# A change to a kernel

A Trainium2 kernel in Tile for eight cores. Each change is traced through the code before it is run; then its result is given, and at the end why.

## The inputs

From the reference program:

~~~python
kernel_name = 'mk_vit_tower_postln_d1_tok_img512_r4_fbab72'
~~~

The reference program's inputs, by name, type and shape, before any split over the cores:

~~~text
x: bfloat16 [64, 84, 84, 3]
L0_tok_conv_w: bfloat16 [16, 16, 15, 128]
L0_tok_conv_b: bfloat16 [128]
L0_tok_gamma: bfloat16 [128]
L0_tok_beta: bfloat16 [128]
L0_tok_dense_w: bfloat16 [128, 128]
L0_tok_dense_b: bfloat16 [128]
L0_attn_K1_w: bfloat16 [128, 128]
L0_attn_K1_b: bfloat16 [128]
L0_attn_Q1_w: bfloat16 [128, 128]
L0_attn_K2_w: bfloat16 [128, 128]
L0_attn_K2_b: bfloat16 [128]
L0_attn_Q2_w: bfloat16 [128, 128]
L0_attn_V_w: bfloat16 [128, 128]
L0_attn_lambda_q1: bfloat16 [8, 1]
L0_attn_lambda_k1: bfloat16 [8, 1]
L0_attn_lambda_q2: bfloat16 [8, 1]
L0_attn_lambda_k2: bfloat16 [8, 1]
L0_attn_gn_w: bfloat16 [128]
L0_attn_gn_b: bfloat16 [128]
L0_attn_out_w: bfloat16 [128, 128]
L0_attn_out_b: bfloat16 [128]
L0_ffn_gfc1_w: bfloat16 [128, 128]
L0_ffn_gfc1_b: bfloat16 [128]
L0_ffn_gfc2_w: bfloat16 [8, 128]
L0_ffn_gfc2_b: bfloat16 [8]
L0_ffn_W1: bfloat16 [512, 128]
L0_ffn_b1: bfloat16 [512]
L0_ffn_W2: bfloat16 [128, 512]
L0_ffn_b2: bfloat16 [128]
L0_ffn_ln_g: bfloat16 [128]
L0_ffn_ln_b: bfloat16 [128]
L0_ffn_tv_W1: bfloat16 [8, 512, 128]
L0_ffn_tv_b1: bfloat16 [8, 512]
L0_ffn_tv_W2: bfloat16 [8, 128, 512]
L0_ffn_tv_b2: bfloat16 [8, 128]
L0_ffn_tv_ln_g: bfloat16 [8, 128]
L0_ffn_tv_ln_b: bfloat16 [8, 128]
~~~

## The kernel

This version passes the check below.

~~~python
import contextlib
import concourse.bass as bass
from concourse import mybir
from concourse.libnrt import PhysicalAddress
from concourse.replica_groups import logical_to_physical_core_id
from concourse.kernels.custom_comms.operand import get_peer_info
BF = mybir.dt.bfloat16
F32 = mybir.dt.float32
ACT = mybir.ActivationFunctionType
ALU = mybir.AluOpType
AX = mybir.AxisListType
def input_shard_spec():
    c8 = ("core_a", "core_b", "hbm")
    return {"x": (c8, None, None, None), "L0_ffn_tv_W1": (c8, None, None), "L0_ffn_tv_W2": (c8, None, None)}
def _t(h):
    return h[tuple(slice(None) for _ in h.shape)]
def _d(h, offset, dims):
    return bass.AP(_t(h).tensor, offset, [list(d) for d in dims])
def kernel(tc, ins, outs):
    nc = tc.nc
    I = lambda n: ins[n]
    out = outs[0]
    with tc.sbuf_pool(name="sb", bufs=1) as sb, tc.psum_pool(name="ps", bufs=1) as ps:
        ncnt = [0]
        def S(shape, dt, name):
            return sb.tile(shape, dt, name=name)
        def PB(bank, shape, dt, name):
            ncnt[0] += 1
            return ps.tile(shape, dt, name=f"{name}_{ncnt[0]}", offset=2048 * bank)
        def after(*ins):
            es = contextlib.ExitStack()
            for i in ins:
                es.enter_context(tc.issue_after(i.ins))
            return es
        nc.scalar.preload_act_table_set("natural_log_exp_and_others")
        xt = S([40, 5 + 18 * 252], BF, "xt")
        onesq = S([128, 512], BF, "onesq")
        nc.vector.memset(onesq[:], 1.0)
        nc.vector.memset(xt[0:8, 0:257], 0.0)
        wc = S([128, 2, 5, 384], BF, "wc")
        nc.sync.dma_start(out=xt[8:40, 2:4541], in_=_d(I("x"), 15 * 252 - 3, [[4032, 4], [21168, 8], [1, 4539]]))
        nc.sync.dma_start(out=xt[0:8, 257:4541], in_=_d(I("x"), 0, [[21168, 8], [1, 4284]]))
        wb = S([96, 5, 384], BF, "wb")
        for h in range(2):
            nc.sync.dma_start(
                out=wc[:, h, :, :],
                in_=_d(I("L0_tok_conv_w"), h * 128 * 1920, [[1920, 128], [1, 1920]]),
            )
        for a, b in [(0, 3), (3, 5)]:
            nc.sync.dma_start(out=wb[:, a:b, :], in_=_d(I("L0_tok_conv_w"), 5 * 16 * 1920 + a * 384, [[1920, 96], [1, (b - a) * 384]]))
        xq = S([40, 18, 54], BF, "xq")
        SL = {2: 0, 3: 1, 4: 2, 0: 3}
        xqc = S([40, 4, 976], BF, "xqc")
        nc.vector.memset(xqc[:, :, 972:976], 0.0)
        wrm = PB(7, [128, 512], F32, "wrm")
        for i in range(7):
            nc.tensor.matmul(wrm[:], onesq[:, 0:128], onesq[:], start=True, stop=True)
        nc.tensor.matmul(wrm[:, 0:320], onesq[:, 0:128], onesq[:, 0:320], start=True, stop=True)
        ident = S([128, 128], BF, "ident")
        nc.gpsimd.memset(ident[:], 1.0)
        nc.gpsimd.affine_select(out=ident[:], in_=ident[:], compare_op=ALU.is_equal, fill=0.0, base=0,
                                pattern=[[-1, 128]], channel_multiplier=1)
        PBASE = 56
        pm = S([128, 336], BF, "pm")
        nc.vector.memset(pm[:], 0.0)
        nc.vector.tensor_copy(
            pm[:, PBASE:PBASE + 144].rearrange("p (a b) -> p a b", a=8)[:, :, 0:16],
            ident[:].rearrange("p (a b) -> p a b", a=8),
        )
        zt = S([128, 8, 32], BF, "zt")
        qt = S([128, 2, 8, 32], BF, "qt")
        vbd = S([128, 8, 2, 4, 16], BF, "vbd")
        nc.vector.memset(zt[:], 0.0)
        nc.vector.memset(qt[:], 0.0)
        nc.vector.memset(vbd[:], 0.0)
        zer = S([128, 128], BF, "zer")
        nc.vector.memset(zer[:], 0.0)
        cbc = S([128, 1], BF, "cbc")
        nc.gpsimd.dma_start(out=cbc[:], in_=_d(I("L0_tok_conv_b"), 0, [[1, 128], [1, 1]]))
        vec = S([8, 128], BF, "vec")
        vecs = ["L0_tok_dense_b", "L0_attn_out_b", "L0_tok_conv_b", "L0_tok_gamma", "L0_tok_beta",
                "L0_attn_gn_w", "L0_attn_gn_b", "L0_ffn_gfc1_b"]
        gl = []
        def G(f, *a, **k):
            with after(*gl):
                gl[:] = [f(*a, **k)]
            return gl[0]
        for i, n in enumerate(vecs[0:2]):
            G(nc.gpsimd.dma_start, out=vec[i:i + 1, :], in_=_d(I(n), 0, [[128, 1], [1, 128]]))
        wn = S([128, 8, 128], BF, "wn")
        wnames = ["L0_attn_Q1_w", "L0_attn_Q2_w", "L0_attn_K1_w", "L0_attn_K2_w", "L0_attn_V_w", "L0_attn_out_w", "L0_ffn_gfc1_w"]
        dw = S([128, 128], BF, "dw")
        nc.sync.dma_start(out=dw[:], in_=_t(I("L0_tok_dense_w")))
        for i, n in enumerate(wnames):
            nc.sync.dma_start(out=wn[:, i, :], in_=_t(I(n)))
        nc.sync.dma_start(out=wn[0:8, 7, :], in_=_t(I("L0_ffn_gfc2_w")))
        w1n = S([128, 2, 4, 128], BF, "w1n")
        w2n = S([128, 2, 512], BF, "w2n")
        nc.sync.dma_start(out=w1n[:, 0, :, :], in_=_d(I("L0_ffn_tv_W1"), 0, [[512, 128], [1, 512]]))
        nc.sync.dma_start(out=w2n[:, 0, :], in_=_d(I("L0_ffn_tv_W2"), 0, [[512, 128], [1, 512]]))
        nc.sync.dma_start(out=w1n[:, 1, :, :], in_=_d(I("L0_ffn_W1"), 0, [[512, 128], [1, 512]]))
        nc.sync.dma_start(out=w2n[:, 1, :], in_=_t(I("L0_ffn_W2")))
        cen = S([128, 128], BF, "cen")
        tvb1 = S([128, 512], BF, "tvb1")
        tvb2 = S([9, 128], BF, "tvb2")
        tvb2c = S([128, 128], BF, "tvb2c")
        lnt = S([9, 2, 128], BF, "lnt")
        nc.sync.dma_start(out=tvb2[0:8, :], in_=_t(I("L0_ffn_tv_b2")))
        nc.sync.dma_start(out=tvb2[8:9, :], in_=_d(I("L0_ffn_b2"), 0, [[128, 1], [1, 128]]))
        for i, (a, b) in enumerate([("L0_ffn_tv_ln_g", "L0_ffn_ln_g"), ("L0_ffn_tv_ln_b", "L0_ffn_ln_b")]):
            nc.sync.dma_start(out=lnt[0:8, i, :], in_=_t(I(a)))
            nc.sync.dma_start(out=lnt[8:9, i, :], in_=_d(I(b), 0, [[128, 1], [1, 128]]))
        hones = S([128, 64], BF, "hones")
        gmat = S([128, 128], BF, "gmat")
        gx = S([128, 25, 8], BF, "gx")
        coef = S([9, 2, 128], BF, "coef")
        xb = xt[:].ap[0][0]
        nc.vector.tensor_copy(xq[:], bass.AP(xt[:].tensor, 2 + 48, [[xb, 40], [252, 18], [1, 54]]))
        for j in (0, 3, 4, 2):
            d_ = xqc[:, SL[j], 0:972].rearrange("p (c r x) -> p c r x", c=3, r=18)
            s_ = bass.AP(xt[:].tensor, 2 + 48 * j, [[xb, 40], [1, 3], [252, 18], [3, 18]])
            if j == 0:
                nc.vector.tensor_copy(d_, s_)
                dv_p = nc.vector.memset(d_[:, :, :, 0:1], 0.0)
            elif j == 2:
                for c in (2, 1, 0):
                    d1, s1 = d_[:, c], bass.AP(s_.tensor, s_.offset + c, [[xb, 40], [252, 18], [3, 18]])
                    if c:
                        G(nc.gpsimd.tensor_copy, d1, s1)
                    else:
                        with after(dv_p):
                            dv_j = nc.vector.tensor_copy(d1, s1)
            else:
                nc.scalar.activation(d_, s_, ACT.Copy)
        for i, n in enumerate(vecs):
            if i > 1:
                G(nc.gpsimd.dma_start, out=vec[i:i + 1, :], in_=_d(I(n), 0, [[128, 1], [1, 128]]))
        G(nc.gpsimd.tensor_scalar_add, cen[:], ident[:], -1.0 / 128.0)
        lamr = S([128, 4], BF, "lamr")
        for i, n in enumerate(["L0_attn_lambda_q1", "L0_attn_lambda_q2", "L0_attn_lambda_k1", "L0_attn_lambda_k2"]):
            G(nc.gpsimd.dma_start, out=lamr[:, i:i + 1], in_=_d(I(n), 0, [[1, 8], [0, 16], [1, 1]]))
        gb2c = S([8, 1], BF, "gb2c")
        gb2r = S([128, 8], BF, "gb2r")
        G(nc.gpsimd.dma_start, out=gb2r[:], in_=_d(I("L0_ffn_gfc2_b"), 0, [[0, 128], [1, 8]]))
        G(nc.gpsimd.dma_start, out=gb2c[:], in_=_d(I("L0_ffn_gfc2_b"), 0, [[1, 8], [1, 1]]))
        lmul = S([128, 2], F32, "lmul")
        G(nc.gpsimd.tensor_mul, lmul[:], lamr[:, 0:2], lamr[:, 2:4])
        sel = S([16, 4, 128], BF, "sel")
        G(nc.gpsimd.memset, sel[:], 0.0)
        G(nc.gpsimd.tensor_scalar_mul, sel[:].rearrange("r g (a k) -> r g a k", a=4)[:, :, :, 0:25],
                                    bass.AP(ident[:].tensor, 0, [[ident[:].ap[0][0], 16], [1, 4], [4, 4], [0, 25]]), -1.0)
        nc.vector.memset(tvb1[:], 0.0)
        nc.vector.memset(tvb2c[:], 0.0)
        cst = S([128, 128], BF, "cst")
        nc.vector.memset(cst[:], 0.0)
        nc.sync.dma_start(out=tvb1[0:8, :], in_=_t(I("L0_ffn_tv_b1")))
        nc.sync.dma_start(out=tvb1[8:9, :], in_=_d(I("L0_ffn_b1"), 0, [[512, 1], [1, 512]]))
        R0, GR = [-1, 10, 6], [7, 7, 4]
        xka = S([128, 5, 200], BF, "xka")
        xkb = S([128, 4, 200], BF, "xkb")
        xp = PB(0, [128, 2, 1024], BF, "xp")
        def xtr(j, t):
            g, c = divmod(t, 3)
            r, n = R0[g] + 1, GR[g]
            m = 18 * n
            if j == 1:
                src = bass.AP(xq[:].tensor, r * 54 + c, [[xq[:].ap[0][0], 40], [3, m]])
            else:
                m = 128
                k = c * 324 + r * 18
                src = xqc[:, SL[j], k:k + 128]
            bk, tt = (0, t) if t < 5 else (1, t - 5)
            return nc.tensor.transpose(xp[0:m, bk, tt * 200 + j * 40:tt * 200 + j * 40 + 40], src, ident[0:40, 0:40])
        SH = [(0, 0), (0, -1), (0, 1), (-1, 0), (1, 0)]
        fp = [PB(4 + g, [128, 384], F32, "fp") for g in range(3)]
        we = [S([128, 384], BF, f"we{g}") for g in range(3)]
        M = [128, 128, 72]
        P0 = [0, 8, 5]
        WS = [wc[:, 0], wc[:, 1], wb[:]]
        pe_x = []
        def fold(g, i0, i1):
            k = 96 if g == 2 else 128
            for i in range(i0, i1):
                a, b = SH[i]
                off = PBASE + (R0[g] - P0[g] - a) * 18 - 1 - b
                pe_x[:] = [nc.tensor.matmul(fp[g][0:M[g], :], pm[0:k, off:off + M[g]], WS[g][:, i, :], start=(i == 0), stop=(i == 4))]
        for j in (1, 3, 0, 2, 4):
            with after(*pe_x):
                for t in range(9):
                    x_ = xtr(j, t)
            pe_x[:] = [x_]
        dv_xk = nc.vector.tensor_copy(xka[0:126, 0:5, :], xp[0:126, 0, 0:1000].rearrange("p (t c) -> p t c", t=5))
        nc.scalar.activation(xkb[0:126, 0:1, :], xp[0:126, 1, 0:200].rearrange("p (t c) -> p t c", t=1), ACT.Copy)
        nc.scalar.activation(xkb[0:72, 1:4, :], xp[0:72, 1, 200:800].rearrange("p (t c) -> p t c", t=3), ACT.Copy)
        with after(dv_j):
            wcq = S([128, 3, 256], BF, "wcq")
            nc.vector.memset(wcq[:, 1:3], 0.0)
            nc.vector.memset(hones[:], 0.0)
            for a in range(4):
                nc.vector.memset(hones[32 * a:32 * a + 25, 16 * a:16 * a + 16], 1.0)
            nc.vector.memset(gmat[:], 0.0)
            for g in range(4):
                nc.vector.memset(gmat[32 * g:32 * g + 32, 32 * g:32 * g + 32], 1.0)
        for g in range(3):
            with after(*pe_x):
                fold(g, 0, 5)
            if g == 1:
                dv_w1 = nc.vector.tensor_copy(we[g][0:M[g]], fp[g][0:M[g]])
            else:
                nc.scalar.activation(we[g][0:M[g]], fp[g][0:M[g]], ACT.Copy)
        with after(dv_w1):
            nc.vector.memset(gx[:], 1.0)
            for i, (ce, cb) in enumerate([(0.030029296875, 0.76171875), (0.03 - 0.030029296875, 0.76 - 0.76171875)]):
                nc.vector.memset(coef[:, i], ce)
            at0 = S([128, 2, 2, 4, 32], BF, "at0")
            nc.vector.memset(at0[:], 0.0)
        pq = []
        def P(f, *a, **k):
            with after(*pq):
                pq[:] = [f(*a, **k)]
            return pq[0]
        MM, TR = nc.tensor.matmul, nc.tensor.transpose
        cp = PB(3, [128, 512], F32, "cp")
        yp = PB(7, [128, 200], F32, "yp")
        wp = PB(2, [128, 8, 128], BF, "wp")
        wpk = PB(1, [128, 2, 128], BF, "wpk")
        wqk = S([128, 2, 8, 2, 16], BF, "wqk")
        def wqk_copy(u):
            nc.vector.tensor_copy(wqk[:, u].rearrange("p h m d -> p m h d"), (wp, wpk)[u][:, 0:2, :].rearrange("p m (h d) -> p m h d", h=8))
        for t in range(9):
            g, c = divmod(t, 3)
            K = 18 * GR[g]
            xk = xka[0:K, t, :] if t < 5 else xkb[0:K, t - 5, :]
            P(MM, yp[:], we[g][0:K, c * 128:c * 128 + 128], xk, start=(t == 0), stop=(t == 8))
            if t == 5:
                for i in range(2):
                    P(TR, wp[:, i, :], wn[:, i, :], ident[:])
                wqk_copy(0)
        yb = S([128, 8, 25], BF, "yb")
        ypv = yp[:].rearrange("p (j i b) -> p b i j", j=5, i=5)
        ybv = yb[:].rearrange("p b (i j) -> p b i j", i=5)
        dv_y = nc.vector.tensor_add(ybv, ypv, bass.AP(cbc[:].tensor, 0, [[cbc[:].ap[0][0], 128], [0, 8], [0, 5], [0, 5]]))
        P(MM, cp[:, 484:492], vec[:], ident[0:8, 0:8], start=True, stop=True)
        colb = S([128, 8], BF, "colb")
        ac_c = nc.scalar.activation(colb[:], cp[:, 484:492], ACT.Copy)
        cf = S([128, 8], F32, "cf")
        with after(dv_y):
            dv_z = nc.vector.tensor_copy(cf[:], cp[:, 484:492])
        for i in range(2):
            P(TR, wpk[:, i, :], wn[:, 2 + i, :], ident[:])
        dwp = PB(0, [128, 128], BF, "dwp")
        P(TR, dwp[:], dw[:], ident[:])
        with after(dv_z):
            wqk_copy(1)
        dwT = S([128, 128], BF, "dwT")
        with after(ac_c):
            ac_c = nc.scalar.activation(dwT[:], dwp[:], ACT.Copy)
        yc = PB(4, [128, 200], F32, "yc")
        P(MM, yc[:], cen[:], yb[:].rearrange("p b s -> p (b s)"), start=True, stop=True)
        P(MM, cp[:, 482:483], dw[:], colb[:, 4:5], start=True, stop=True)
        zb = S([128, 1], F32, "zb")
        nc.vector.tensor_add(zb[:], cp[:, 482:483], cf[:, 0:1])
        zbb = S([128, 1], BF, "zbb")
        dq = [nc.vector.tensor_copy(zbb[:], zb[:])]
        aq = []
        def D(f, *a, **k):
            with after(*dq):
                dq[:] = [f(*a, **k)]
            return dq[0]
        def A(*a, **k):
            with after(*aq):
                aq[:] = [nc.scalar.activation(*a, **k)]
            return aq[0]
        sq = S([128, 200], BF, "sq")
        with after(ac_c):
            A(sq[:], yc[:], ACT.Square)
        wcp = PB(1, [128, 512], F32, "wcp")
        P(MM, wcp[:], dwT[:], wqk[:].rearrange("p u h m d -> p (u h m d)"), start=True, stop=True)
        D(nc.vector.tensor_scalar_mul, wcq[:, 0], wcp[:, 0:256], cf[:, 3:4])
        wk_ = wcp[:, 256:512].rearrange("p (h m d) -> p m h d", h=8, m=2)
        wo_ = wcq[:].ap[0][0]
        D(nc.vector.tensor_scalar_mul, bass.AP(wcq[:].tensor, 256, [[wo_, 128], [272, 2], [32, 8], [1, 16]]), wk_, cf[:, 3:4])
        vp = PB(5, [128, 200], F32, "vp")
        P(MM, vp[:], onesq[:, 0:128], sq[:], start=True, stop=True)
        wd = S([128, 128], BF, "wd")
        A(wd[:], dw[:], ACT.Copy, scale=cf[:, 3:4])
        rs1 = S([128, 200], F32, "rs1")
        w_ = wqk[:].rearrange("p u h m d -> p (u h m d)")
        for g in range(2):
            P(MM, cp[:, 480 + g:481 + g], w_[:, g * 128:g * 128 + 128], zbb[:], start=True, stop=True)
        HS = [slice(0, 100), slice(100, 200)]
        yn = S([128, 200], BF, "yn")
        for T in (1, 0):
            A(rs1[:, HS[T]], vp[:, HS[T]], ACT.Ln, bias=1e-3, scale=1.0 / 128.0)
        for T in (1, 0):
            A(rs1[:, HS[T]], rs1[:, HS[T]], ACT.Exp, scale=-0.5)
            D(nc.vector.tensor_mul, yn[:, HS[T]], yc[:, HS[T]], rs1[:, HS[T]])
        qkc = S([128, 2], F32, "qkc")
        D(nc.vector.tensor_copy, qkc[:], cp[:, 480:482])
        for i in (4, 5):
            P(TR, wp[:, i, :], wn[:, i, :], ident[:])
        wrest = S([128, 392], BF, "wrest")
        A(wrest[:, 0:256], wp[:, 4:6, :].rearrange("p i d -> p (i d)"), ACT.Copy)
        wv, wo, wg1, wg2 = wrest[:, 0:128], wrest[:, 128:256], wrest[:, 256:384], wrest[:, 384:392]
        for i, (ce, cb) in enumerate([(0.030029296875, 0.76171875), (0.03 - 0.030029296875, 0.76 - 0.76171875)]):
            nc.gpsimd.affine_select(out=coef[:, i], in_=coef[:, i], compare_op=ALU.is_ge, fill=cb, base=7,
                                    pattern=[[0, 128]], channel_multiplier=-1)
        wown = [S([128, 4, 128], BF, f"wown{u}") for u in range(2)]
        wbase = S([128, 8, 128], BF, "wbase")
        wall = [S([128, 8, 4, 128], BF, f"wall{u}") for u in range(2)]
        def share(u):
            with tc.collective(replica_groups=[list(range(8))], shared_outs=[wall[u][:]], sems=1) as cc:
                (recv,) = cc.sems
                inc = cc.remote_dma_broadcast_einops(wall[u][:].rearrange("p e w d -> p e (w d)"), wown[u][:].rearrange("p w d -> p (w d)"),
                                                     remote_sem=recv, repeat="R p f -> S p R f")
                cc.wait_inc(recv, inc, acquire=[wall[u][:]])
        def fw_transpose(u, w, bank):
            tw = PB(bank, [128, 4, 128], F32 if w else BF, "tw")
            for ft in range(4):
                if w == 0:
                    P(TR, tw[:, ft, :], w1n[:, u, ft, :], ident[:])
                else:
                    P(MM, tw[:, ft, :], w2n[:, u, :].rearrange("p (f t) -> p t f", t=4)[:, ft, :], cen[:], start=True, stop=True)
            return tw
        for h in range(2):
            tw = PB(6 + h, [128, 2, 128], BF, "tw")
            for i in range(2):
                P(TR, tw[:, i, :], w1n[:, 0, 2 * h + i, :], ident[:])
            if h:
                D(nc.vector.tensor_copy, wown[0][:, 2:4], tw[:])
            else:
                A(wown[0][:, 0:2], tw[:], ACT.Copy)
        share(0)
        q0 = PB(2, [128, 500], F32, "q0")
        qk = {1: [PB(g, [128, 3, 100], F32, "qk1")[:] for g in range(2)],
              0: [t.rearrange("p (u s) -> p u s", u=3) for t in (cp[:, 0:300], q0[:, 0:300])]}
        for T in (1, 0):
            for g in range(2):
                for u in range(3):
                    P(MM, qk[T][g][:, u, :], wcq[:, u, g * 128:g * 128 + 128], yn[:, HS[T]], start=True, stop=True)
        zp = q0[:, 300:500]
        P(MM, zp, wd[:], yn[:], start=True, stop=True)
        def q_evac(T, g):
            o_, i_ = qt[:, g, 4 * T:4 * T + 4, 0:25], qk[T][g][:, 0, :].rearrange("p (b s) -> p b s", b=4)
            if g == 0:
                D(nc.vector.tensor_add, o_, i_, bass.AP(qkc[:].tensor, 0, [[qkc[:].ap[0][0], 128], [0, 4], [0, 25]]))
            else:
                A(o_, i_, ACT.Identity, bias=qkc[:, 1:2])
        kbd = [S([128, 2, 200], BF, f"kbd{g}") for g in range(2)]
        def k_evac(T, g):
            o_, i_ = kbd[g][:, :, HS[T]], qk[T][g][:, 1:3, :]
            if g == 0:
                D(nc.vector.tensor_copy, o_, i_)
            else:
                A(o_, i_, ACT.Copy)
        for g in range(2):
            q_evac(1, g)
            k_evac(1, g)
        A(zt[:, :, 0:25], zp.rearrange("p (b s) -> p b s", b=8), ACT.Identity, bias=zb[:, 0:1])
        for g in range(2):
            q_evac(0, g)
            k_evac(0, g)
        sp = [PB(4 + 2 * h, [128, 2, 512], F32, "sp") for h in range(2)]
        def scores(T, a0, a1):
            for i4 in range(4):
                b = T * 4 + i4
                for hg in range(2):
                    for a in range(a0, a1):
                        o_ = sp[a // 2][32 * i4:32 * i4 + 32, a % 2, T * 100 + hg * 50:T * 100 + hg * 50 + 50]
                        P(MM, o_, qt[32 * a:32 * a + 32, hg, b, :], kbd[hg][32 * a:32 * a + 32, :, b * 25:b * 25 + 25],
                          start=True, stop=True, tile_position=(32 * a, 32 * i4))
        st1 = PB(0, [128, 4, 4, 25], F32, "st1")
        def scores_t(hg):
            for m in range(2):
                for i4 in range(4):
                    b = 4 + i4
                    for a in range(4):
                        e = slice(32 * a, 32 * a + 32)
                        P(MM, st1[32 * a:32 * a + 25, hg * 2 + m, i4, :], kbd[hg][e, m, b * 25:b * 25 + 25],
                          qt[e, hg, b, 0:25], start=False, stop=False, tile_position=(32 * a, 32 * a))
        c2 = S([128, 1], BF, "c2")
        sv = [[t[:, :, T * 100:T * 100 + 100].rearrange("p a (g k) -> p a g k", k=25) for t in sp] for T in range(2)]
        mx0 = S([128, 4, 4, 1], F32, "mx0")
        mx1 = S([128, 16], BF, "mx1")
        mx1v = mx1[:].rearrange("p (a g) -> p a g", a=4)
        mxT = S([16, 128], BF, "mxT")
        e0 = S([128, 4, 4, 25], F32, "e0")
        att = [S([128, 2, 2, 4, 32], BF, "att0"), S([128, 2, 2, 4, 25], BF, "att1")]
        AH = [slice(0, 2), slice(2, 4)]
        scores(1, 0, 4)
        P(MM, st1[:].rearrange("p g i q -> p (g i q)"), zer[:], onesq[:, 0:400], start=True, stop=False)
        for h in range(2):
            D(nc.vector.tensor_reduce, out=mx1v[:, AH[h]], in_=sv[1][h], op=ALU.max, axis=AX.X)
        lexp = S([128, 2], F32, "lexp")
        A(lexp[:], lmul[:], ACT.Exp)
        lneg = S([128, 1], F32, "lneg")
        nc.gpsimd.tensor_sub(lneg[:], lexp[:, 1:2], lexp[:, 0:1])
        nc.gpsimd.tensor_scalar_add(lneg[:], lneg[:], -0.2)
        vps = PB(1, [128, 8, 2, 16], F32, "vps")
        for b in range(8):
            for a in range(4):
                P(MM, vps[32 * a:32 * a + 32, b], zt[:, b, :], wv.rearrange("p (g a d) -> p a g d", g=2, a=4)[:, a], start=True, stop=True)
        for a in range(4):
            e = slice(32 * a, 32 * a + 32)
            A(vbd[e, :, :, a, :], vps[e], ACT.Copy)
        scores(0, 0, 2)
        D(nc.vector.tensor_reduce, out=mx0[:, 0:2, :, 0], in_=sv[0][0], op=ALU.max, axis=AX.X)
        scores(0, 2, 4)
        D(nc.vector.tensor_reduce, out=mx0[:, 2:4, :, 0], in_=sv[0][1], op=ALU.max, axis=AX.X)
        mt = cp[0:16, 320:448]
        P(MM, mt, mx1[:], ident[:], start=True, stop=True)
        D(nc.vector.tensor_copy, mxT[:], mt)
        scores_t(0)
        scores_t(1)
        at0v = at0[:, :, :, :, 0:25].rearrange("p g m a k -> p a (g m) k")
        for h, t in zip(AH, sv[0]):
            D(nc.vector.tensor_sub, e0[:, h], t, mx0[:, h].to_broadcast([128, 2, 4, 25]))
            A(at0v[:, h], e0[:, h], ACT.Exp, scale=0.25)
        for g4 in range(4):
            P(MM, st1[:, g4], sel[:, g4, :], mxT[:].rearrange("p (i q) -> p i q", i=4)[:, :, 0:25], start=False, stop=(g4 == 3))
        A(att[1][:].rearrange("p g m i q -> p (g m i q)"), st1[:].rearrange("p g i q -> p (g i q)"), ACT.Exp, scale=0.25)
        tw = PB(2, [128, 2, 128], F32, "tw")
        for i in range(2):
            P(MM, tw[:, i, :], w2n[:, 0, :].rearrange("p (f t) -> p t f", t=4)[:, i, :], cen[:], start=True, stop=True)
        A(wown[1][:, 0:2], tw[:], ACT.Copy)
        P(MM, cp[:, 316:317], wo, colb[:, 6:7], start=True, stop=True)
        D(nc.vector.scalar_tensor_tensor, c2[:], cp[:, 316:317], cf[:, 1:2], zb[:], op0=ALU.add, op1=ALU.add)
        att0v = att[0][:].rearrange("p g m i q -> p (g m) (i q)")
        for h in range(2):
            tp = PB(6 + h, [128, 2, 128], BF, "tp")
            for q in range(2):
                P(TR, tp[:, q, :], at0[:].rearrange("p g m a k -> p (g m) (a k)")[:, 2 * h + q, :], ident[:])
            D(nc.vector.tensor_copy, att0v[:, 2 * h:2 * h + 2], tp[:])
        gb2f = S([8, 1], F32, "gb2f")
        nc.gpsimd.tensor_copy(gb2f[:], gb2c[:])
        tvm = S([9, 2], F32, "tvm")
        D(nc.vector.tensor_reduce, out=tvm[:, 0:1], in_=tvb2[:], op=ALU.add, axis=AX.X)
        nc.gpsimd.tensor_scalar_mul(tvm[:, 1:2], tvm[:, 0:1], 1.0 / 128.0)
        nc.gpsimd.tensor_scalar_sub(tvb2c[0:9], tvb2[:], tvm[:, 1:2])
        o = S([128, 8, 25], F32, "o")
        st = S([128, 2, 8], BF, "st")
        ops = {}
        for T in (1, 0):
            atv = att[T][:]
            op = PB([5, 4][T], [128, 2, 2, 4, 32], F32, f"op{T}")
            ops[T] = op
            for hg in range(2):
                h = slice(64 * hg, 64 * hg + 64)
                if True:
                    P(MM, op[h, 1, :, :, 0:25], hones[:], atv[:, hg, :, :, 0:25], start=True, stop=True)
            for hg in range(2):
                h = slice(64 * hg, 64 * hg + 64)
                for i4 in range(4):
                    pe_o = P(MM, op[h, 0, :, i4, 0:25], vbd[:, T * 4 + i4, hg].rearrange("p a d -> p (a d)"),
                                            atv[:, hg, :, i4, 0:25], start=True, stop=True)
        tw = PB(0, [128, 2, 128], F32, "tw")
        for i in range(2):
            pe_o = P(MM, tw[:, i, :], w2n[:, 0, :].rearrange("p (f t) -> p t f", t=4)[:, 2 + i, :], cen[:], start=True, stop=True)
        osq = S([128, 8, 25], F32, "osq")
        rS = [S([128, 2, 4, 25], F32, f"rS{T}") for T in range(2)]
        ow = [S([128, 2, 4, 25], F32, f"ow{T}") for T in range(2)]
        im = [slice(0, 4), slice(4, 8)]
        for T in (1, 0):
            A(rS[T][:], ops[T][:, 1, :, :, 0:25], ACT.Ln)
            A(rS[T][:], rS[T][:], ACT.Exp, scale=-1.0)
        A(wown[1][:, 2:4], tw[:], ACT.Copy)
        share(1)
        def owm(T):
            D(nc.vector.tensor_mul, ow[T][:], ops[T][:, 0, :, :, 0:25], rS[T][:])
        def odiff(T):
            D(nc.vector.scalar_tensor_tensor, o[:, im[T]], ow[T][:, 1], lneg[:, 0:1], ow[T][:, 0], op0=ALU.mult, op1=ALU.add)
        def sums(k, T):
            with nc.allow_low_precision("matmul operand"):
                D(nc.vector.tensor_reduce, out=st[:, k, im[T]], in_=[o, osq][k][:, im[T]], op=ALU.add, axis=AX.X)
        wdC = S([128, 128], BF, "wdC")
        wosC = S([128, 128], BF, "wosC")
        owm(1)
        with after(pe_o):
            nc.tensor.matmul(cp[0:1, 320:448], c2[:], cen[:], start=True, stop=True)
            nc.tensor.matmul(cp[:, 0:128], dwT[:], cen[:], start=True, stop=True)
            nc.tensor.matmul(cp[:, 128:256], wn[:, 5, :], cen[:], start=True, stop=True)
        with after(pe_o):
            wp2 = PB(2, [128, 136], BF, "wp2")
            nc.tensor.transpose(wp2[:, 0:128], wn[:, 6, :], ident[:])
            nc.tensor.transpose(wp2[:, 128:136], wn[0:8, 7, :], ident[0:8, 0:8])
            lp = PB(7, [128, 256], F32, "lp")
            for i in range(2):
                pe_lp = nc.tensor.matmul(lp[:], coef[:, i], lnt[:].rearrange("p a b -> p (a b)"), start=(i == 0), stop=(i == 1))
        lng = S([128, 2, 128], F32, "lng")
        A(wosC[:], cp[:, 128:256], ACT.Copy, scale=cf[:, 5:6])
        odiff(1)
        A(osq[:, im[1]], o[:, im[1]], ACT.Square)
        owm(0)
        sums(0, 1)
        A(cst[0:1, :], cp[0:1, 320:448], ACT.Copy)
        odiff(0)
        A(osq[:, im[0]], o[:, im[0]], ACT.Square)
        sums(1, 1)
        sums(0, 0)
        sums(1, 0)
        with after(pe_lp):
            twb = [fw_transpose(1, 0, 0)]
        def hv(ap, T):
            return ap.rearrange("p (s b) -> p s b", b=8)[:, :, im[T]]
        gp = [PB(5 - T, [128, 2, 4, 1], F32, "gp") for T in range(2)]
        gv = S([128, 8], F32, "gv")
        grs = S([128, 8, 1], F32, "grs")
        oc = S([128, 8, 25], F32, "oc")
        on = S([128, 25, 8], BF, "on")
        def g_sum(T):
            P(MM, gp[T][:, :, :, 0], gmat[:], st[:, :, im[T]], start=True, stop=True)
        def g_var(T):
            A(gv[:, im[T]], gp[T][:, 0, :, 0], ACT.Square, scale=1.0 / 800.0)
            D(nc.vector.scalar_tensor_tensor, gv[:, im[T]], gp[T][:, 1, :, 0], 1.0 / 800.0, gv[:, im[T]], op0=ALU.mult, op1=ALU.subtract)
        def g_cen(T):
            D(nc.vector.scalar_tensor_tensor, oc[:, im[T]], gp[T][:, 0].to_broadcast([128, 4, 25]), -1.0 / 800.0, o[:, im[T]], op0=ALU.mult, op1=ALU.add)
        def g_ln(T):
            A(grs[:, im[T], 0], gv[:, im[T]], ACT.Ln, bias=1e-5)
        def g_exp(T):
            A(grs[:, im[T]], grs[:, im[T]], ACT.Exp, scale=-0.5)
        def g_on(T):
            D(nc.vector.tensor_mul, on[:, :, im[T]].rearrange("p s b -> p b s"), oc[:, im[T]], grs[:, im[T]].to_broadcast([128, 4, 25]))
        hx = S([128, 25, 8], BF, "hx")
        hxf = hx[:].rearrange("p s b -> p (s b)")
        s2 = S([128, 2, 100], BF, "s2")
        rb = S([128, 2, 100], BF, "rb")
        r2 = S([128, 2, 100], F32, "r2")
        ghm = S([128, 2, 100], F32, "ghm")
        ghr = S([128, 2, 100], F32, "ghr")
        ghs = S([128, 8], BF, "ghs")
        rp, v2, gh = [None] * 2, [None] * 2, [None] * 2
        warm_t = []
        def warm(n):
            if not warm_t:
                warm_t.append(PB(2, [128, 128], F32, "w"))
            for _ in range(n):
                P(MM, warm_t[0][:], onesq[:, 0:128], onesq[:, 0:128], start=True, stop=True)
        def r_base(T):
            rp[T] = PB([3, 6][T], [128, 100], F32, "rp")
            P(MM, rp[T][:], cst[:], onesq[:, 0:100], start=True, stop=False)
            P(MM, rp[T][:], wdC[:], yn[:, HS[T]].rearrange("p (b s) -> p s b", b=4), start=False, stop=False)
        def r_on(T):
            P(MM, rp[T][:], wosC[:], on[:, :, im[T]], start=False, stop=True)
        def r_sq(T):
            A(s2[:, T], rp[T][:], ACT.Square)
        def r_copy(T):
            D(nc.vector.tensor_copy, rb[:, T], rp[T][:])
        def r_var(T):
            v2[T] = PB([4, 5][T], [128, 100], F32, "v2")
            P(MM, v2[T][:], onesq[:, 0:128], s2[:, T], start=True, stop=True)
        def r_ln(T):
            A(r2[:, T], v2[T][:], ACT.Ln, bias=1e-5, scale=1.0 / 128.0)
        def r_exp(T):
            A(r2[:, T], r2[:, T], ACT.Exp, scale=-0.5)
        def gate1(T):
            gh[T] = PB([0, 7][T], [128, 100], F32, "gh")
            P(MM, gh[T][:], wg1, rb[:, T], start=True, stop=True)
        def gate_m(T):
            D(nc.vector.tensor_mul, ghm[:, T], gh[T][:], r2[:, T])
        def hx_m(T):
            v = lambda a: a.rearrange("p (s b) -> p s b", b=4)
            D(nc.vector.tensor_mul, hx[:, :, im[T]], v(rp[T][:]), v(r2[:, T]))
        def gate_r(T):
            A(ghr[:, T], ghm[:, T], ACT.Relu, bias=cf[:, 7:8])
        def gate_s(T):
            with nc.allow_low_precision("matmul operand"):
                D(nc.vector.tensor_reduce, out=ghs[:, im[T]], in_=ghr[:, T].rearrange("p (s b) -> p b s", b=4), op=ALU.add, axis=AX.X)
        A(lng[:].rearrange("p a b -> p (a b)"), lp[:], ACT.Copy)
        g_sum(1)
        g_var(1)
        A(wdC[:], cp[:, 0:128], ACT.Copy, scale=cf[:, 3:4])
        g_cen(1)
        g_ln(1)
        g_sum(0)
        g_var(0)
        g_exp(1)
        A(wrest[:, 256:392], wp2[:], ACT.Copy)
        twb.append(fw_transpose(1, 1, 1))
        g_cen(0)
        g_on(1)
        g_ln(0)
        g_exp(0)
        r_base(1)
        r_base(0)
        r_on(1)
        D(nc.vector.tensor_copy, wbase[:, 0:2], twb[0][:, 0:2])
        g_on(0)
        r_sq(1)
        A(wbase[:, 2:4], twb[0][:, 2:4], ACT.Copy)
        r_copy(1)
        r_on(0)
        r_var(1)
        gate1(1)
        D(nc.vector.tensor_copy, wbase[:, 4:6], twb[1][:, 0:2])
        r_sq(0)
        r_ln(1)
        r_copy(0)
        r_var(0)
        warm(4)
        D(nc.vector.tensor_copy, wbase[:, 6:8], twb[1][:, 2:4])
        gate1(0)
        r_exp(1)
        r_ln(0)
        r_exp(0)
        gate_m(1)
        hx_m(1)
        gate_m(0)
        gate_r(1)
        gate_r(0)
        hx_m(0)
        gate_s(1)
        gate_s(0)
        G = S([128, 8, 8], BF, "G")
        xg = S([128, 8, 25, 8], BF, "xg")
        def gscale(dst, src, e0=0, e1=8):
            n = e1 - e0
            s_ = bass.AP(src.tensor, src.offset, [[src.ap[0][0], 128], [0, n], [8, 25], [1, 8]])
            g_ = bass.AP(G[:].tensor, 8 * e0, [[G[:].ap[0][0], 128], [8, n], [0, 25], [1, 8]])
            return nc.vector.tensor_mul(dst[:, e0:e1], s_, g_)
        gq = PB(6, [128, 8, 8], F32, "gq")
        FB = [0, 5, 4, 1]
        pe_f = [None]
        fps = []
        def fbase(ft):
            fps.append(PB(FB[ft], [128, 200], F32, f"f1{ft}"))
            P(MM, fps[ft][:], wbase[:, ft, :], hxf, start=True, stop=False)
        warm(7)
        fbase(0)
        fbase(1)
        for b in (4, 5, 6, 7, 0, 1, 2, 3):
            pe_gq = P(MM, gq[:, b, :], bass.AP(ghs[:].tensor, b, [[ghs[:].ap[0][0], 128], [0, 128]]), wg2, start=True, stop=True)
        fbase(2)
        fbase(3)
        gq2 = PB(7, [8, 8], F32, "gq2")
        pe_gq = P(MM, gq2[:], wg2, ghs[:], start=True, stop=True)
        gb = bass.AP(gb2r[:].tensor, 0, [[gb2r[:].ap[0][0], 128], [1, 8], [0, 8]])
        nc.vector.scalar_tensor_tensor(G[:], gq[:].rearrange("p b e -> p e b"), 1.0 / 25.0, gb, op0=ALU.mult, op1=ALU.add)
        for e0, e1 in [(0, 1), (1, 3), (3, 8)]:
            dv_x = gscale(xg[:], hx[:], e0, e1)
        gqb = bass.AP(gq2[:].tensor, gq2[:].offset, [[gq2[:].ap[0][0], 8], [0, 25], [1, 8]])
        nc.scalar.activation(gx[0:8], gqb, ACT.Identity, bias=gb2f[:, 0:1], scale=1.0 / 25.0)
        gxf = gx[:].rearrange("p s b -> p (s b)")
        H = [(0, 128), (128, 200)]
        hl = [S([128, 128], F32, f"hl{u}") for u in range(2)]
        mine = [S([128, 128], BF, "mine0"), S([72, 128], BF, "mine1")]
        hr = S([128, 4, 200], BF, "hr")
        hg_ = [S([128, 8, 25, 8], BF, f"hg{ft}") for ft in range(4)]
        def f1e(ft, e0, e1):
            for e in range(e0, e1):
                pe_f[0] = nc.tensor.matmul(fps[ft][:], wall[0][:, e, ft, :], xg[:, e].rearrange("p s b -> p (s b)"), start=False, stop=(e == 7))
        def f1(ft, e0):
            f1e(ft, e0, 8)
            nc.scalar.activation(hr[:, ft, :], fps[ft][:], ACT.Relu)
            src = hr[:, ft, :]
            for e0 in ([0, 4] if ft == 3 else [0]):
                gscale(hg_[ft][:], src, e0, e0 + 4 if ft == 3 else 8)
        fo = [PB(2, [128, 128], F32, "fo0"), None]
        foT = PB(3, [128, 72], F32, "foT")
        def f2(u, ft, e0=0, e1=8):
            h = slice(*H[u])
            def mm(tok, w, **kw):
                if u == 0:
                    return nc.tensor.matmul(fo[0][:], tok, w, **kw)
                return nc.tensor.matmul(foT[:], w, tok, **kw)
            if ft < 0:
                mm(hxf[:, h], cen[:], start=True, stop=False)
                return
            if e0 == 0:
                mm(hr[:, ft, h], wbase[:, 4 + ft, :], start=False, stop=False)
            for e in range(e0, e1):
                if u == 0 and ft == 3 and e == 0:
                    nc.tensor.matmul(fo[1][:], rT[:], ident[:], start=True, stop=True)
                if ft == 3 and e == 0:
                    mm(gxf[:, h], tvb2c[:], start=False, stop=False)
                pe_f[0] = mm(hg_[ft][:, e].rearrange("p s b -> p (s b)")[:, h], wall[1][:, e, ft, :], start=False, stop=(ft == 3 and e == 7))
        with after(pe_gq):
            for u in (1, 0):
                f2(u, -1)
        fo[1] = PB(7, [72, 128], F32, "fo1")
        def f1b(ft):
            pe_f[0] = nc.tensor.matmul(fps[ft][:], tvb1[:].rearrange("p (f t) -> p t f", t=4)[:, ft, :], gxf, start=False, stop=False)
        f1e(0, 0, 1)
        f1e(1, 0, 1)
        with after(pe_f[0]):
            f1b(0)
            f1b(1)
        for ft in range(2):
            with after(pe_f[0]):
                f1e(ft, 1, 3)
        with after(pe_f[0]):
            f1b(2)
            f1b(3)
        with after(pe_f[0]):
            hqp = PB(6, [128, 2, 128], F32, "hqp")
            for u in range(2):
                n = H[u][1] - H[u][0]
                pe_f[0] = nc.tensor.matmul(hqp[0:n, u, :], hxf[:, slice(*H[u])], ident[:], start=True, stop=True)
        for u in range(2):
            n = H[u][1] - H[u][0]
            with after(dv_x):
                nc.vector.tensor_add(hl[u][0:n], hqp[0:n, u, :], lng[0:n, 1, :])
        for ft, e0 in [(0, 3), (1, 3), (2, 0), (3, 0)]:
            with after(pe_f[0]):
                f1(ft, e0)
        rT = S([128, 72], BF, "rT")
        for u, ft in [(1, 0), (0, 0), (1, 1), (0, 1), (1, 2)]:
            f2(u, ft)
        f2(0, 2, 0, 2)
        with after(pe_f[0]):
            f2(1, 3)
        nc.scalar.activation(rT[:], foT[:], ACT.Copy)
        with after(pe_f[0]):
            f2(0, 2, 2)
        f2(0, 3)
        def rstd(varap, name):
            r = S([varap.shape[0], 1], F32, name)
            nc.scalar.activation(r[:], varap, ACT.Ln, bias=1e-5)
            nc.scalar.activation(r[:], r[:], ACT.Exp, scale=-0.5)
            return r
        SP_ = [(0, 16), (16, 9)]
        N = [128, 72]
        r3 = [S([N[u], 1], F32, f"r3{u}") for u in range(2)]
        t1 = [S([N[u], 128], F32, f"t1{u}") for u in range(2)]
        t2 = [S([N[u], 128], F32, f"t2{u}") for u in range(2)]
        s6 = [S([N[u], 6], F32, f"s6{u}") for u in range(2)]
        mv = [S([N[u], 2], F32, f"mv{u}") for u in range(2)]
        last = []
        def dv(f, *a, **k):
            with after(*last):
                last[:] = [f(*a, **k)]
        def sq3(u):
            s3 = S([N[u], 128], F32, f"s3{u}")
            nc.scalar.activation(s3[:], fo[u][:], ACT.Square, accum_out=r3[u][:])
            nc.scalar.activation(r3[u][:], r3[u][:], ACT.Ln, bias=1e-5, scale=1.0 / 128.0)
            nc.scalar.activation(r3[u][:], r3[u][:], ACT.Exp, scale=-0.5)
        def gain(u):
            dv(nc.vector.tensor_mul, t1[u][:], fo[u][:], lng[0:N[u], 0, :])
        def resid(u):
            dv(nc.vector.scalar_tensor_tensor, t2[u][:], t1[u][:], r3[u][:, 0:1], hl[u][0:N[u]], op0=ALU.mult, op1=ALU.add)
        def bn(u):
            dv(nc.vector.bn_stats, s6[u][:], t2[u][:])
        def aggr(u):
            dv(nc.vector.bn_aggr, mv[u][:], s6[u][:])
        def fin(u):
            r = rstd(mv[u][:, 1:2], f"r4{u}")
            dv(nc.vector.tensor_scalar, mine[u][:], t2[u][:], mv[u][:, 0:1], r[:, 0:1], op0=ALU.subtract, op1=ALU.mult)
        sq3(1)
        gain(1)
        resid(1)
        sq3(0)
        for f, u in [(gain, 0), (bn, 1), (resid, 0), (aggr, 1), (bn, 0), (aggr, 0), (fin, 1), (fin, 0)]:
            f(u)
        for u in (1, 0):
            s0, n = SP_[u]
            [nc.scalar, nc.sync][u].dma_start(out=_d(out, s0 * 128, [[128, n], [3200, 8], [1, 128]]), in_=mine[u][:])
        land = tc.dram_tile([1600, 128], BF, name="land")
        ld = land[:]
        rest = [bass.AP(ld.tensor, ld.offset + 25600 + s0 * 128, [[3200, 56], [1, n * 128]]) for s0, n in SP_]
        with tc.collective(replica_groups=[list(range(8))], shared_outs=[ld], sems=2) as cc:
            for arm in tc.SwitchCoreId([mybir.EngineType.Pool, mybir.EngineType.SP], n=256):
                rank = arm.logical % 8
                base = arm.logical - rank
                addr = [PhysicalAddress.from_phys(logical_to_physical_core_id(base + r, arm.node_id_4), arm.node_id_4) for r in range(8)]
                to = get_peer_info(arm.pa, addr[0])
                for u in (1, 0):
                    s0, n = SP_[u]
                    if rank:
                        dst = bass.AP(ld.tensor, ld.offset + rank * 25600 + s0 * 128, [[128, n], [3200, 8], [1, 128]])
                        cc.remote_dma(dst, mine[u][:], remote_sem=cc.sems[u], pid=to.peer_pid,
                                      routing_id=to.peer_routing_id, dma_engine_mask=to.peer_dma_mask)
                if rank == 0:
                    cc.wait_entry_barrier(synchronizes=[ld])
                    inc = sum(get_peer_info(p, addr[0]).peer_dma_mask.bit_count() for p in addr[1:])
                    for u in (1, 0):
                        s0, n = SP_[u]
                        cc.wait_inc(cc.sems[u], inc, acquire=[rest[u]])
                        nc.sync.dma_start(out=_d(out, 25600 + s0 * 128, [[3200, 56], [1, n * 128]]), in_=rest[u])
~~~

## The check

Each version is built for the chip and then run in the instruction-level simulator with its race detector on. The run must end, and the outputs must be finite and agree with the reference within bounds. A version can fail by a data race, a semaphore race, a deadlock, NaN or inf, wrong values, a read of memory that it has not written, or a refusal by the build. The simulator fills memory that was never written with NaN and refuses most reads of bytes that still belong to an earlier tile. Tile gives a tile its slot at its first write; tiles of one tag take their slots in the order in which the code first writes them, while other ready work may be reordered; a deadlock over slots is found when the kernel is built.

## Change 1, to the kernel above

~~~diff
--- before.py
+++ after.py
@@ -11,7 +11,7 @@
 AX = mybir.AxisListType
 def input_shard_spec():
     c8 = ("core_a", "core_b", "hbm")
-    return {"x": (c8, None, None, None), "L0_ffn_tv_W1": (c8, None, None), "L0_ffn_tv_W2": (c8, None, None)}
+    return {"x": (c8, None, None, None), "L0_ffn_tv_W1": (c8, None, None), "L0_ffn_tv_W2": (c8, None, None), "L0_ffn_tv_b1": (c8, None)}
 def _t(h):
     return h[tuple(slice(None) for _ in h.shape)]
 def _d(h, offset, dims):
@@ -101,7 +101,8 @@
         nc.sync.dma_start(out=w1n[:, 1, :, :], in_=_d(I("L0_ffn_W1"), 0, [[512, 128], [1, 512]]))
         nc.sync.dma_start(out=w2n[:, 1, :], in_=_t(I("L0_ffn_W2")))
         cen = S([128, 128], BF, "cen")
-        tvb1 = S([128, 512], BF, "tvb1")
+        b1s = S([128, 2, 4], BF, "b1s")
+        w1d = S([128, 2, 4, 128], BF, "w1d")
         tvb2 = S([9, 128], BF, "tvb2")
         tvb2c = S([128, 128], BF, "tvb2c")
         lnt = S([9, 2, 128], BF, "lnt")
@@ -149,12 +150,11 @@
         G(nc.gpsimd.memset, sel[:], 0.0)
         G(nc.gpsimd.tensor_scalar_mul, sel[:].rearrange("r g (a k) -> r g a k", a=4)[:, :, :, 0:25],
                                     bass.AP(ident[:].tensor, 0, [[ident[:].ap[0][0], 16], [1, 4], [4, 4], [0, 25]]), -1.0)
-        nc.vector.memset(tvb1[:], 0.0)
         nc.vector.memset(tvb2c[:], 0.0)
         cst = S([128, 128], BF, "cst")
         nc.vector.memset(cst[:], 0.0)
-        nc.sync.dma_start(out=tvb1[0:8, :], in_=_t(I("L0_ffn_tv_b1")))
-        nc.sync.dma_start(out=tvb1[8:9, :], in_=_d(I("L0_ffn_b1"), 0, [[512, 1], [1, 512]]))
+        nc.sync.dma_start(out=b1s[:, 0, :], in_=_d(I("L0_ffn_tv_b1"), 0, [[4, 128], [1, 4]]))
+        nc.sync.dma_start(out=b1s[:, 1, :], in_=_d(I("L0_ffn_b1"), 0, [[4, 128], [1, 4]]))
         R0, GR = [-1, 10, 6], [7, 7, 4]
         xka = S([128, 5, 200], BF, "xka")
         xkb = S([128, 4, 200], BF, "xkb")
@@ -318,19 +318,10 @@
             tw = PB(bank, [128, 4, 128], F32 if w else BF, "tw")
             for ft in range(4):
                 if w == 0:
-                    P(TR, tw[:, ft, :], w1n[:, u, ft, :], ident[:])
+                    P(TR, tw[:, ft, :], w1d[:, u, ft, :], ident[:])
                 else:
                     P(MM, tw[:, ft, :], w2n[:, u, :].rearrange("p (f t) -> p t f", t=4)[:, ft, :], cen[:], start=True, stop=True)
             return tw
-        for h in range(2):
-            tw = PB(6 + h, [128, 2, 128], BF, "tw")
-            for i in range(2):
-                P(TR, tw[:, i, :], w1n[:, 0, 2 * h + i, :], ident[:])
-            if h:
-                D(nc.vector.tensor_copy, wown[0][:, 2:4], tw[:])
-            else:
-                A(wown[0][:, 0:2], tw[:], ACT.Copy)
-        share(0)
         q0 = PB(2, [128, 500], F32, "q0")
         qk = {1: [PB(g, [128, 3, 100], F32, "qk1")[:] for g in range(2)],
               0: [t.rearrange("p (u s) -> p u s", u=3) for t in (cp[:, 0:300], q0[:, 0:300])]}
@@ -394,8 +385,11 @@
         lexp = S([128, 2], F32, "lexp")
         A(lexp[:], lmul[:], ACT.Exp)
         lneg = S([128, 1], F32, "lneg")
-        nc.gpsimd.tensor_sub(lneg[:], lexp[:, 1:2], lexp[:, 0:1])
-        nc.gpsimd.tensor_scalar_add(lneg[:], lneg[:], -0.2)
+        G(nc.gpsimd.tensor_sub, lneg[:], lexp[:, 1:2], lexp[:, 0:1])
+        G(nc.gpsimd.tensor_scalar_add, lneg[:], lneg[:], -0.2)
+        for u in range(2):
+            G(nc.gpsimd.tensor_sub, w1d[:, u], w1n[:, u], w1n[:, u, :, 127:128].to_broadcast([128, 4, 128]))
+            G(nc.gpsimd.tensor_copy, w1d[:, u, :, 127], b1s[:, u, :])
         vps = PB(1, [128, 8, 2, 16], F32, "vps")
         for b in range(8):
             for a in range(4):
@@ -419,10 +413,9 @@
         for g4 in range(4):
             P(MM, st1[:, g4], sel[:, g4, :], mxT[:].rearrange("p (i q) -> p i q", i=4)[:, :, 0:25], start=False, stop=(g4 == 3))
         A(att[1][:].rearrange("p g m i q -> p (g m i q)"), st1[:].rearrange("p g i q -> p (g i q)"), ACT.Exp, scale=0.25)
-        tw = PB(2, [128, 2, 128], F32, "tw")
-        for i in range(2):
-            P(MM, tw[:, i, :], w2n[:, 0, :].rearrange("p (f t) -> p t f", t=4)[:, i, :], cen[:], start=True, stop=True)
-        A(wown[1][:, 0:2], tw[:], ACT.Copy)
+        tw = fw_transpose(0, 1, 2)
+        A(wown[1][:], tw[:], ACT.Copy)
+        share(1)
         P(MM, cp[:, 316:317], wo, colb[:, 6:7], start=True, stop=True)
         D(nc.vector.scalar_tensor_tensor, c2[:], cp[:, 316:317], cf[:, 1:2], zb[:], op0=ALU.add, op1=ALU.add)
         att0v = att[0][:].rearrange("p g m i q -> p (g m) (i q)")
@@ -453,9 +446,6 @@
                 for i4 in range(4):
                     pe_o = P(MM, op[h, 0, :, i4, 0:25], vbd[:, T * 4 + i4, hg].rearrange("p a d -> p (a d)"),
                                             atv[:, hg, :, i4, 0:25], start=True, stop=True)
-        tw = PB(0, [128, 2, 128], F32, "tw")
-        for i in range(2):
-            pe_o = P(MM, tw[:, i, :], w2n[:, 0, :].rearrange("p (f t) -> p t f", t=4)[:, 2 + i, :], cen[:], start=True, stop=True)
         osq = S([128, 8, 25], F32, "osq")
         rS = [S([128, 2, 4, 25], F32, f"rS{T}") for T in range(2)]
         ow = [S([128, 2, 4, 25], F32, f"ow{T}") for T in range(2)]
@@ -463,8 +453,6 @@
         for T in (1, 0):
             A(rS[T][:], ops[T][:, 1, :, :, 0:25], ACT.Ln)
             A(rS[T][:], rS[T][:], ACT.Exp, scale=-1.0)
-        A(wown[1][:, 2:4], tw[:], ACT.Copy)
-        share(1)
         def owm(T):
             D(nc.vector.tensor_mul, ow[T][:], ops[T][:, 0, :, :, 0:25], rS[T][:])
         def odiff(T):
@@ -478,8 +466,12 @@
         with after(pe_o):
             nc.tensor.matmul(cp[0:1, 320:448], c2[:], cen[:], start=True, stop=True)
             nc.tensor.matmul(cp[:, 0:128], dwT[:], cen[:], start=True, stop=True)
-            nc.tensor.matmul(cp[:, 128:256], wn[:, 5, :], cen[:], start=True, stop=True)
-        with after(pe_o):
+            pe_o = nc.tensor.matmul(cp[:, 128:256], wn[:, 5, :], cen[:], start=True, stop=True)
+        pq[:] = [pe_o]
+        tw1 = fw_transpose(0, 0, 0)
+        A(wown[0][:], tw1[:], ACT.Copy)
+        share(0)
+        with after(*pq):
             wp2 = PB(2, [128, 136], BF, "wp2")
             nc.tensor.transpose(wp2[:, 0:128], wn[:, 6, :], ident[:])
             nc.tensor.transpose(wp2[:, 128:136], wn[0:8, 7, :], ident[0:8, 0:8])
@@ -487,7 +479,6 @@
             for i in range(2):
                 pe_lp = nc.tensor.matmul(lp[:], coef[:, i], lnt[:].rearrange("p a b -> p (a b)"), start=(i == 0), stop=(i == 1))
         lng = S([128, 2, 128], F32, "lng")
-        A(wosC[:], cp[:, 128:256], ACT.Copy, scale=cf[:, 5:6])
         odiff(1)
         A(osq[:, im[1]], o[:, im[1]], ACT.Square)
         owm(0)
@@ -498,8 +489,6 @@
         sums(1, 1)
         sums(0, 0)
         sums(1, 0)
-        with after(pe_lp):
-            twb = [fw_transpose(1, 0, 0)]
         def hv(ap, T):
             return ap.rearrange("p (s b) -> p s b", b=8)[:, :, im[T]]
         gp = [PB(5 - T, [128, 2, 4, 1], F32, "gp") for T in range(2)]
@@ -521,6 +510,9 @@
         def g_on(T):
             D(nc.vector.tensor_mul, on[:, :, im[T]].rearrange("p s b -> p b s"), oc[:, im[T]], grs[:, im[T]].to_broadcast([128, 4, 25]))
         hx = S([128, 25, 8], BF, "hx")
+        G(nc.gpsimd.memset, hx[:], 1.0)
+        hr0 = S([128, 25, 8], BF, "hr0")
+        hr0f = hr0[:].rearrange("p s b -> p (s b)")
         hxf = hx[:].rearrange("p s b -> p (s b)")
         s2 = S([128, 2, 100], BF, "s2")
         rb = S([128, 2, 100], BF, "rb")
@@ -557,16 +549,18 @@
             P(MM, gh[T][:], wg1, rb[:, T], start=True, stop=True)
         def gate_m(T):
             D(nc.vector.tensor_mul, ghm[:, T], gh[T][:], r2[:, T])
-        def hx_m(T):
+        def hx_m(T, dst=hx, n=127):
             v = lambda a: a.rearrange("p (s b) -> p s b", b=4)
-            D(nc.vector.tensor_mul, hx[:, :, im[T]], v(rp[T][:]), v(r2[:, T]))
+            D(nc.vector.tensor_mul, dst[0:n, :, im[T]], v(rp[T][0:n]), v(r2[0:n, T]))
         def gate_r(T):
             A(ghr[:, T], ghm[:, T], ACT.Relu, bias=cf[:, 7:8])
         def gate_s(T):
             with nc.allow_low_precision("matmul operand"):
                 D(nc.vector.tensor_reduce, out=ghs[:, im[T]], in_=ghr[:, T].rearrange("p (s b) -> p b s", b=4), op=ALU.add, axis=AX.X)
-        A(lng[:].rearrange("p a b -> p (a b)"), lp[:], ACT.Copy)
+        A(wosC[:], cp[:, 128:256], ACT.Copy, scale=cf[:, 5:6])
+        pq[:] = [pe_lp]
         g_sum(1)
+        twb = [fw_transpose(1, 0, 0)]
         g_var(1)
         A(wdC[:], cp[:, 0:128], ACT.Copy, scale=cf[:, 3:4])
         g_cen(1)
@@ -580,6 +574,7 @@
         g_on(1)
         g_ln(0)
         g_exp(0)
+        A(lng[:].rearrange("p a b -> p (a b)"), lp[:], ACT.Copy)
         r_base(1)
         r_base(0)
         r_on(1)
@@ -610,6 +605,8 @@
         hx_m(0)
         gate_s(1)
         gate_s(0)
+        hx_m(1, hr0, 128)
+        hx_m(0, hr0, 128)
         G = S([128, 8, 8], BF, "G")
         xg = S([128, 8, 25, 8], BF, "xg")
         def gscale(dst, src, e0=0, e1=8):
@@ -663,7 +660,7 @@
                     return nc.tensor.matmul(fo[0][:], tok, w, **kw)
                 return nc.tensor.matmul(foT[:], w, tok, **kw)
             if ft < 0:
-                mm(hxf[:, h], cen[:], start=True, stop=False)
+                mm(hr0f[:, h], cen[:], start=True, stop=False)
                 return
             if e0 == 0:
                 mm(hr[:, ft, h], wbase[:, 4 + ft, :], start=False, stop=False)
@@ -677,29 +674,19 @@
             for u in (1, 0):
                 f2(u, -1)
         fo[1] = PB(7, [72, 128], F32, "fo1")
-        def f1b(ft):
-            pe_f[0] = nc.tensor.matmul(fps[ft][:], tvb1[:].rearrange("p (f t) -> p t f", t=4)[:, ft, :], gxf, start=False, stop=False)
-        f1e(0, 0, 1)
-        f1e(1, 0, 1)
-        with after(pe_f[0]):
-            f1b(0)
-            f1b(1)
-        for ft in range(2):
-            with after(pe_f[0]):
-                f1e(ft, 1, 3)
-        with after(pe_f[0]):
-            f1b(2)
-            f1b(3)
+        for ft, e0, e1 in [(0, 0, 1), (1, 0, 1), (0, 1, 3), (1, 1, 3), (2, 0, 1)]:
+            with after(pe_f[0] or pe_gq):
+                f1e(ft, e0, e1)
         with after(pe_f[0]):
             hqp = PB(6, [128, 2, 128], F32, "hqp")
             for u in range(2):
                 n = H[u][1] - H[u][0]
-                pe_f[0] = nc.tensor.matmul(hqp[0:n, u, :], hxf[:, slice(*H[u])], ident[:], start=True, stop=True)
+                pe_f[0] = nc.tensor.matmul(hqp[0:n, u, :], hr0f[:, slice(*H[u])], ident[:], start=True, stop=True)
         for u in range(2):
             n = H[u][1] - H[u][0]
             with after(dv_x):
                 nc.vector.tensor_add(hl[u][0:n], hqp[0:n, u, :], lng[0:n, 1, :])
-        for ft, e0 in [(0, 3), (1, 3), (2, 0), (3, 0)]:
+        for ft, e0 in [(0, 3), (1, 3), (2, 1), (3, 0)]:
             with after(pe_f[0]):
                 f1(ft, e0)
         rT = S([128, 72], BF, "rT")
~~~

### Trace

1. Hunks in order.
- `input_shard_spec` shards `L0_ffn_tv_b1`.
- `tvb1` goes; `b1s` [128,2,4] and `w1d` [128,2,4,128] arrive.
- The bias DMAs now fill `b1s`.
- `fw_transpose` with w == 0 reads `w1d`; the early `share(0)` and its bank 6 and 7 tiles go.
- The `lneg` operations join chain `G`, followed by two `w1d` pairs.
- `wown[1]` is made whole in bank 2 and `share(1)` moves up; the bank 0 half goes.
- `tw1` in bank 0 fills `wown[0]`, then `share(0)`.
- `wosC`, `twb[0]` and `lng` move later.
- `hx` is memset to 1.0 and written on rows 0:127; `hr0` holds all 128 rows.
- `f1b` goes; the f1 partial loops change.

2. Is the algebra right? `cst`, `wdC` and `wosC` all pass through `cen`, so the channels of `rp` sum to zero up to rounding, and `r2` is the same on every partition. Then x127 = −Σ(d<127) x_d, and Σ W[f,d]x_d = Σ(d<127)(W[f,d]−W[f,127])x_d. Row 127 is free to carry a 1 against the bias. The diagonal of `cen`, 1 − 1/128 = 0.9921875, is exact in bf16. The leftover mean is a sum of bf16 roundings, about sqrt(128)·0.002 ≈ 0.02, multiplied by one weight. This is of the same order as rounding already present.

3. Does the bias index match? `w1n[p,u,t,d]` is flat 512p+128t+d, so it is row f = 4p+t. `b1s[p,u,t]` comes from `[[4, 128], [1, 4]]`, which is b1[4p+t]: p=0 gives 0..3, p=64 gives 256..259, p=127 gives 508..511. The copy into `w1d[:, u, :, 127]` puts it at (p,t), and the transpose lands it on partition 127, column p of block t. The removed `tvb1` used "(f t) -> t f" with the same f = 4p+t. The sharded tensor was (8,512) (it filled `tvb1[0:8, :]`), so each core holds its own 512 values at offset 0.

4. Does the gate reach row 127? `gq` takes a broadcast of `ghs` as stationary, so all 128 partitions hold the gate and `xg[127] = 1·G`. Row 127 of `wall[0][:, e]` is expert e's bias. For the base, `fbase` multiplies `hxf` row 127 = 1 by `wbase` row 127 = b1. This replaces both parts of the removed `f1b`. `gx` and `tvb2c` still serve f2.

5. Who else read the old `hx`? `f2(u,-1)` and `hqp` need the true 127th channel, and both now read `hr0f`. `gscale` and `fbase` read the version holding ones. The gate path reads `rb`, which still has 128 rows. No reader of the true channel is left on `hx`.

6. Is every new byte written first? `b1s` gets both halves by DMA. `w1d[:, u]` is wholly written by the subtraction, then column 127 is overwritten. `hx` is wholly memset, then `dst[0:n, :, im[T]]` with n = 127 covers both batch halves. `hr0` is covered by T = 1 and 0 at n = 128. Tile orders these dependencies across engines.

7. Are the operands legal? The subtraction is bf16 in SBUF on GpSimd; `w1n[:, u, :, 127:128]` broadcasts a size-1 dim to [128,4,128]. The step-128 write keeps partitions on dim 0. `hx_m` has one PSUM and one SBUF input, within the Trainium skill's PSUM rule of one tensor input from PSUM for VectorE. GpSimd touches no PSUM.

8. Is name `G` still a function? `G = S([128, 8, 8], BF, "G")` comes after the last `gate_s`; all new `G(...)` calls, the `hx` memset included, stand above it. `hx` exists when the default `dst=hx` is evaluated. `pe_f[0] or pe_gq` picks `pe_gq` on the first pass and the last f1e afterwards. Whether the handle type has an unusual truth value is not printed; even then the fallback is still a valid predecessor.

9. Slots of bank 2: `q0` is last read by the `zt` activation, ahead on A. `fw_transpose(0,1,2)` is [128,4,128] fp32 = 2048 bytes, exactly one bank, four disjoint single matmuls. A `start` clears bits, not data, so the four do not disturb each other. `A(wown[1][:], tw)` frees it before `wp2`, whose matmuls follow `tw1` on PE.

10. Slots of bank 0: `st1` is released by the `att[1]` activation. `tw1` waits on that, on `w1d`, and on the `cp` matmuls through `pq[:] = [pe_o]`. Those matmuls need `c2`, earlier on D. `A(wown[0][:], tw1)` follows the `rS` activations, which need only `ops`. Then `twb[0]` comes after `g_sum(1)`; its predecessor's reader is already earlier on A. `gh[0]` then follows the two `wbase` copies. No link points backwards.

11. Do the moved activations close a cycle? `wosC` and `wdC` read `cp` (bank 3) before `r_base(0)` needs bank 3; `r_on(1)` reads `wosC`, long issued. `lng` reads `lp` (bank 7) after `g_exp(0)`, which depends on `g_sum(0)`; the next bank 7 user is `gate1(1)`, later on PE. `g_exp(0)` needs nothing from bank 7.

12. Do the extra `rp` readers block? `hx_m(1, hr0, 128)` holds bank 6 until the end of D; `gq` waits for it. D's tail needs `rp` and `r2` only, not `gq`. `hx_m(0, hr0, 128)` likewise precedes `foT` in bank 3.

13. Is each expert summed once? ft 0: 0, 1–2, 3–7. ft 1: the same. ft 2: 0, then 1–7. ft 3: 0–7. Each group starts in `fbase` before `pe_gq`, and `stop` falls at e = 7.

14. Collectives: `share(1)` now precedes `share(0)`, in the same order on all cores, each with its own `wall[u]` and a `wait_inc` acquiring it. `share(1)` does not depend on `w1d`; `share(0)` does, through `tw1`. The GpSimd chain waits for `lexp`, from `lmul`, already earlier in that chain. The internals of the collective are not printed; nothing shown makes one share wait on a later one.

15. Space: growth is 16 + 2048 + 400 − 1024 bytes per partition, with large slack.

16. Weighing. No fault was found. The riskiest new access is row 127 of `hx`, memset on GpSimd beside VectorE's write of rows 0:127; the write-after-write dependency and `dst[0:n, ...]` with n = 127 close it. Remaining doubt is bf16 rounding of the subtracted weights and unseen collective behaviour. The forecast is that the version passes.

Verdict before the run: it passes the check (chance of passing: 85 in 100).

### Result

The version passed the check.

## Why change 1 passed

A near version deadlocked:

~~~text
concourse.bass_interp.DeadlockException: Deadlock detected!
Tile gh_36_754 (needed by I-755, InstMatmult from kernel.py::220) is waiting for a slot of tag 'offset=14336 bytes=2048 bufs=1 align_bytes=32' of pool 'ps' (bufs=1); all of that tag's slots are held by lp_28_684.
If the tiles on a line above must be live at the same time, raise bufs= for their tag or give some of them another tag.
If tiles on the same bytes must be live at the same time, give one of them other bytes, for example with offset= or a larger ring window.
Core 0, ins I-761, InstMatmult from kernel.py::220 deadlocked waiting for instruction I-755, InstMatmult from kernel.py::220 to start in instruction I-761
[cut]
~~~

From that version to this one:

~~~diff
--- before.py
+++ after.py
@@ -575,4 +575,5 @@
         g_ln(0)
         g_exp(0)
+        A(lng[:].rearrange("p a b -> p (a b)"), lp[:], ACT.Copy)
         r_base(1)
         r_base(0)
@@ -597,5 +598,4 @@
         r_ln(0)
         r_exp(0)
-        A(lng[:].rearrange("p a b -> p (a b)"), lp[:], ACT.Copy)
         gate_m(1)
         hx_m(1)
~~~

The weakest spot is bank 7. `lp` sits there (`lp = PB(7, [128, 256], F32, "lp")`), and its only reader is `A(lng[:]...)`. The next tile there is `gh[1]`, since `PB([0, 7][T], ...)` gives 7 for T = 1.

The code supplies two chains: `A` and `P` each tie every call to the previous one. After `gate1(1)`, chain `P` runs `r_var(0)`, whose result `r_ln(0)` reads on chain `A`.

The near version put the `lng` copy after `r_exp(0)`. So `gate1(1)` waited for `lp` to be released, the release waited for `r_ln(0)`, that waited for `r_var(0)`, and that waited on `P` for `gate1(1)`. The message names the slot: `gh_36_754` waits for the bytes "held by lp_28_684" (offset 14336 = 7 × 2048), and I-761 waits for I-755 to start. Which call I-761 is, the message does not say; a later `P` call, likely.

Here the copy stands straight after `g_exp(0)`. Nothing ahead of it on `A` needs a matmul queued behind `gate1(1)`: what it reads from PSUM comes from earlier TensorE work such as `g_sum(0)`, the transposes and the matmuls into `cp`. The bank can be freed without `gate1(1)`. A tile's slot is released only after all accesses to the tile; the message shows the slot still held by `lp`.

The row-127 bias is kept right by `dst[0:n, :, im[T]]` with n = 127 over the memset of ones, with `hr0` carrying the true channel.

On a chip. No chip run of this version is shown, and a pass in the simulator leaves that open.

The trace in hindsight. The forecast was right. Step 11 decided it: it put `lng` after `g_exp(0)`, named `gate1(1)` as bank 7's next user, and noted that "`g_exp(0)` needs nothing from bank 7".

Step 9 is false in "`q0` is last read by the `zt` activation": `q_evac(0, 1)` and `k_evac(0, 1)` read `q0[:, 0:300]` after it. They too are earlier on `A`, so its conclusion stands.

On step 10's "Those matmuls need `c2`": of the three, only the one into `cp[0:1, 320:448]` reads it; the other two write the same bank of the same tile and follow it in queue order. The order of bank 0's slots does not turn on this point.

Step 14 rested on collective internals that are not printed, and step 8 left the truth value of a handle open. The pass shows that neither does harm in the simulator, and that the rounding of step 2 stays within the check's bounds.

To carry over. When the copy that empties a PSUM tile is moved along a chained engine queue, check that nothing ahead of it on that queue needs a matmul queued behind the next tile of the same bank.
